# A change to a kernel

A Trainium2 kernel in raw Bass. Each change is traced through the code before it is run; then its result is given, and at the end why.

## The inputs

From the reference program:

~~~python
kernel_name = 'mk_decoder_postln_d1_seqx_r2_cdb7c6'
~~~

The reference program's inputs, by name, type and shape:

~~~text
x: float32 [4, 1024, 512]
ctx_1024: float32 [4, 1024, 512]
L0_attn_wq: float32 [512, 512]
L0_attn_bq: float32 [512]
L0_attn_wk: float32 [512, 512]
L0_attn_bk: float32 [512]
L0_attn_wv: float32 [512, 512]
L0_attn_bv: float32 [512]
L0_attn_wo: float32 [512, 512]
L0_attn_bo: float32 [512]
L0_attn_pw1: float32 [3, 256, 512]
L0_attn_pb1: float32 [3, 256]
L0_attn_pw2: float32 [3, 16, 256]
L0_attn_pb2: float32 [3, 16]
L0_attn_sw1: float32 [256, 512]
L0_attn_sb1: float32 [256]
L0_attn_sw2: float32 [3, 256]
L0_attn_sb2: float32 [3]
L0_xattn_W_Q: float32 [16, 512, 32]
L0_xattn_W_K: float32 [16, 512, 32]
L0_xattn_W_V: float32 [16, 512, 32]
L0_xattn_g_w: float32 [512, 512]
L0_xattn_g_b: float32 [512]
L0_xattn_out_w: float32 [512, 512]
L0_xattn_out_b: float32 [512]
L0_ffn_clip_x: float32 [1]
L0_ffn_clip_down: float32 [1]
L0_ffn_w_gate: float32 [1408, 512]
L0_ffn_w_up: float32 [1408, 512]
L0_ffn_w_down: float32 [512, 1408]
~~~

## The kernel

This version passes the check below. Parts that the changes do not touch are left out, as marked.

~~~python
from contextlib import ExitStack
import numpy as np
import concourse.bass as bass
from concourse import mybir
F32 = mybir.dt.float32
F16 = mybir.dt.float16
BF16 = mybir.dt.bfloat16
ALU = mybir.AluOpType
ACT = mybir.ActivationFunctionType
AXX = mybir.AxisListType.X
P = 128
B, L, D, H, HD = 4, 1024, 512, 16, 32
# ... lines 13 to 32 left out
    def wait_ge(self, sem, n):
        if n > self.past.get(id(sem), 0):
            self.past[id(sem)] = n
            self.eng.wait_ge(sem, n)
# ... lines 37 to 39 left out
        self.at, self.before, self.now, self.turn = {}, {}, [None] * n, {}
# ... lines 41 to 51 left out
    for it in plan:
# ... lines 53 to 55 left out
def timed(main, extra):
    extra = sorted(extra, key=lambda v: v[0])
    for i, step in enumerate(main):
# ... lines 59 to 63 left out
def at(first, step, fns):
    return [(first + step * i, f) for i, f in enumerate(fns)]
# ... lines 66 to 75 left out
    def sb(self, n, shape, dt):
        return self.ctx.enter_context(self.nc.sbuf_tensor(f"{self.name}_{n}", shape, dt))
# ... lines 78 to 144 left out
def attention_plan():
    flow = Flow()
    put, after = flow.put, flow.after
# ... lines 148 to 222 left out
    def maxima(u, j, qt, hf, place):
        n = min(512, (qt + 1) * P - hf * 512)
        work = ("max", u, j, qt, hf)
# ... lines 226 to 238 left out
        pe_item(M, place, work, 0.000458 * n + (0.06 if qt // 4 == hf else 0.0),
                lambda: put("DVE", work, 0.07 + 0.00104 * n, out, lambda: not u or has(("nm2", u - 1))),
                lambda: bank_ok("max") and has(("stack", u, "q", qt // 4, j), ("stack", u, "k", hf, j), "init"),
# ... lines 242 to 385 left out
                        done.add(("splitx", 0))
                put("ACT", ("splitx", 0, k), 0.95, lambda: put("DVE", ("splitx", 0, k), 1.15, lo))
                put("DVE", ("sumx", 0, k), 1.13, lambda: k == 3 and policy(0))
            elif item[0] == "masks":
                put("DVE", ("init",), 1.6, lambda: done.add("init"))
    late_half = [(j, qt, 1) for j in range(4) for qt in range(4, 8)]
    early_half = [(j, qt, 0) for j in range(4) for qt in range(8)]
    MAXES = late_half + early_half
    begin()
    bias()
    for u, (b, g) in enumerate(UNITS):
        products = [(n, hf) for hf in (1, 0) for n in "kq"]
        for i, (n, hf) in enumerate(products):
            qk(u, n, hf, [u - 2 + QSPAN * (3 * i + p) / 12 for p in range(3)])
        for i, k in enumerate(MAXES):
            maxima(u, *k, u - 1 + MSPAN * i / 48)
        steps = [(qb, j, kt) for qb in (1, 0) for kt in range(4 * qb + 4) for j in range(4)]
        for i, (qb, j, kt) in enumerate(steps):
            score(u, qb, j, kt, u + i / 48)
    for t in range(NT):
        vt(0, t, [-2 + 0.25 * t] * 3)
    for b in range(B):
        u = 4 * b
        for qb, p0, k0 in ((1, 4.1, 0), (0, 4.5, 4)):
            for k in range(4):
                res(b, qb, k, u + p0 - 0.1 + 0.01 * k)
                wo(b, qb, k, [u + p0 + 0.08 * k + 0.02 * p for p in range(3)])
        if b + 1 < B:
            for k in range(4):
                loadm(b + 1, k, 0.02 + 0.2 * b + 0.04 * k)
                loadx(b + 1, k, u + 1.2 + 0.1 * k)
            for t in range(NT):
                vt(b + 1, t, [u + 2.5 + 0.16 * t + 0.05 * p for p in range(3)])
    for i, (n, h) in enumerate((n, h) for n in (0, 1, 4, 2, 3) for h in range(2)):
        next_weight(n, h, 14.05 + 0.17 * i)
    Q.sort(key=lambda v: v[0])
    loads = sorted((v for v in W if callable(v[1])), key=lambda v: v[0])
    W[:] = sorted((v for v in W if not callable(v[1])), key=lambda v: v[0])
    def pick_pe():
        place = S[0][0] if S else LAST + 2
        if place >= LAST and pf.n == NPX:
            pf.n = NP
        while loads and loads[0][0] <= place:
            loads.pop(0)[1]()
        kept = set()
        for first in V:
            kind, ok = first[1][0][0], first[1][3]
            if kind not in kept and ok():
                V.remove(first)
                return first[1]
            kept.add(kind)
        best = None
        for stream in (S, M, Q, W):
            if stream and (best is None or stream[0][0] < best[0][0]):
                ok = stream[0][1][3]
                if ok is None or ok():
                    best = stream
        return best.pop(0)[1] if best else None
    flow.run(pick_pe)
    assert not (S or M or Q or W or V or any(flow.ready.values())), (S[:1], M[:1], Q[:1], W[:1], V[:1], flow.ready)
    num = {}
    for e in flow.order:
        for it, n in numbered(flow.order[e]).items():
            assert num.setdefault(it, n) == n or it[0] == "pol", it
    return flow.order, num, adder, dict(bk=bk, ob=ob, pf=pf, stage=stage, tmp=tmp, on=on, xt=xt)
def attention_phase(nc, A, x1d, share):
    ph = Phase(nc, "a")
    sb = ph.sb
    order, num, adder, slots = attention_plan()
    bk, ob, pf, stage, tmp, on, xt = (slots[n] for n in ("bk", "ob", "pf", "stage", "tmp", "on", "xt"))
    eps = sb("eps", [P, 1], F32)
    stageb = [sb(f"stage{i}", [P, L], F32) for i in range(2)]
    xh, xl, w1h, w1l = (t[:, :].rearrange("p (k t) -> p k t", k=4) for t in share[:4])
    halves = [t[:, i * 4 * D:(i + 1) * 4 * D].rearrange("p (k o) -> p k o", k=4) for t in share for i in range(2)]
    Wh = {n: sb(f"{n}h", [P, 4, D], F16) for n in ("wv", "wo")}
    Wl = {n: sb(f"{n}l", [P, 4, D], F16) for n in ("wv", "wo")}
    Wh["wq"], Wl["wq"] = halves[8:10]
    Wh["wk"], Wl["wk"] = sb("wkh", [P, 4, D], F16), sb("wkl", [P, 4, D], F16)
    wsum = sb("wsum", [P, 32], F32)
    xmh = sb("xmh", [P, 4, 8], F16)
    sw2, pw2 = sb("sw2", [P, 2, 3], F32), sb("pw2", [P, 6, 16], F32)
    b1 = sb("b1", [P, 8], F32)
    b2 = sb("b2", [4, 51], F32)
    bqk = sb("bqk", [P, 8], F32)
    bvT, bo = sb("bvT", [P, 4], F32), sb("bo", [P, D], F32)
# ... lines 471 to 477 stand in the diff
    tmpb = [sb(f"tmp{i}", [P, 512], F32) for i in range(2)]
    parts = {n: (sb(f"{n}ph", [P, L], F16), sb(f"{n}pl", [P, L], F16)) for n in "qk"}
    V = [sb(f"V{i}", [P, NT, D], F32) for i in range(2)]
    Pf = [sb(f"P{i}", [P, 512], F32) for i in range(NP)]
    Pf += [share[2 + i // 4][:, :].bitcast(F32)[:, 512 * (i % 4):512 * (i % 4) + 512] for i in range(NPX - NP)]
    Oh, Ol = sb("Oh", [P, 4, L], F16), sb("Ol", [P, 4, L], F16)
    onb = [sb(f"on{i}", [P, 512], F32) for i in range(2)]
    bvh, bvl = (onb[1][:, :].bitcast(F16).rearrange("p (s k m) -> p s k m", s=2, k=4)[:, i, :, :] for i in range(2))
    rb = sb("rb", [P, 512], F32)
    rinv = sb("rinv", [P, 16], F32)
    nm = sb("nm", [P, 64], F32)
    nm2 = sb("nm2", [P, 32], F32)
    nmT = sb("nmT", [32, P], F16)
    xtb = [sb(f"xt{i}", [P, D], F32) for i in range(4)]
    st, ag = sb("st", [P, 4, 6], F32), sb("ag", [P, 4, 2], F32)
    sd, rs = sb("sd", [P, 4], F32), sb("rs", [P, 4], F32)
    xm = sb("xm", [P, 4, 4], F32)
    hpre, hid = sb("hpre", [P, 8, 4], F32), sb("hid", [P, 8, 4], F32)
    lg, le, lm, hg = sb("lg", [4, 64], F32), sb("le", [4, 64], F32), sb("lm", [4, 8], F32), sb("hg", [4, 16], F32)
    hgd = sb("hgd", [4, 4, 16], F32)
    gsel, gsc = sb("gsel", [P, 4, 16], F32), sb("gsc", [P, 4, 4], F32)
    qsc, qbi = sb("qsc", [P, 4, 4], F32), sb("qbi", [P, 4, 4], F32)
    bank, obank = ph.banks("mx", 7), ph.banks("o", 1)
    wst = [V[1][:, 0:4, :], V[1][:, 4:8, :]]
    w1st = [flat(t).bitcast(F32).rearrange("p (a b) -> p a b", b=L) for t in (Oh, Ol)]
    WST = {"wk": 0, "wv": 1, "wq": 0, "wo": 1}
    x0st = [V[0][:, 2 * k:2 * k + 2, :].rearrange("p a b -> p (a b)") for k in range(4)]
    w_in = {n: ph.sem(f"{n}_in") for n in ("wk", "wq", "wv", "wo")}
    w1_in = ph.sems("w1a_in w1b_in")
    x_in, xt_in, x1_out = ph.sems("x_in0 x_in1"), ph.sems("xt_in0 xt_in1 xt_in2 xt_in3"), ph.sems("x1o0 x1o1 x1o2 x1o3")
    stack_in = {(s, n, hf, j): ph.sem(f"stack{s}{n}{hf}{j}")
                for s in range(2) for n in "kq" for hf in range(2) for j in range(4)}
    x0_in = ph.sems("x00_in x01_in x02_in x03_in")
    const_in, mask_in, neg_in = ph.sems("const_in mask_in neg_in")
    qk_mm, v_mm, max_mm, nm_mm, sc_mm, pv_mm, sum_mm, wo_mm, pol_mm = ph.sems(
        "qk_mm v_mm max_mm nm_mm sc_mm pv_mm sum_mm wo_mm pol_mm")
    w_hi, x_hi, qk_act, oc_act, p_exp, neg_act, o_hi, pol_act, sd_act, nw_hi = ph.sems(
        "w_hi x_hi qk_act oc_act p_exp neg_act o_hi pol_act sd_act nw_hi")
    w_lo, nw_lo, xm_dve, max_dve, nm2_dve, qk_lo, sum_dve, ri_dve, rr_dve, rt_dve, o_dve, wo_dve, bn_dve, ag_dve, rs_dve = ph.sems(
        "w_lo nw_lo xm_dve max_dve nm2_dve qk_lo sum_dve ri_dve rr_dve rt_dve o_dve wo_dve bn_dve ag_dve rs_dve")
    tn_dve, pol_dve, cast_dve, init_dve, ws_dve = ph.sems("tn_dve pol_dve cast_dve init_dve ws_dve")
    eps_pool, init_pool, add_pool, o_lo, res_pool = ph.sems("eps_pool init_pool add_pool o_lo res_pool")
    add_dve, x_lo, v_act, bvo_mm, bo_dve = ph.sems("add_dve x_lo v_act bvo_mm bo_dve")
    SPLITW = {it[1:]: n for it, n in num.items() if it[0] == "splitw"}
    LASTQK = num[("qk", B - 1, 3, "q", 0)]
    NCONST = 16 * 10
    emptied = {"qk": qk_act, "v": v_act, "max": max_dve, "maxend": neg_act, "sc": p_exp, "sum": rt_dve, "wo": wo_dve, "bvo": bo_dve}
    POL_EMPTIED = {1: 4, 3: 5, 9: 21}
    def bank_of(key):
        return bank[bk.at[key]]
    def stage_free(key):
        if key[0] == "m":
            return xm_dve, num[("sumx", *key[1:])]
        return (x_lo, num[("splitx", *key[1:])]) if key[0] == "x" else (nw_lo, num[("nwlo", *key[1:])])
    def after(key):
        k = bk.before[key]
        if k is None:
            return eps_pool, 0
        if k[0] == "pol":
            return pol_dve, 24 * k[1] + POL_EMPTIED[k[2]]
        return emptied[k[0]], num[k]
    def stacked(u, n, hf, j):
        return stack_in[(u % 2, n, hf, j)], 48 * (u // 2 + 1)
    def added(u, qb, j, kt):
        kind = adder[(u, qb, j)]
        return {"add.p": add_pool, "add.d": add_dve}[kind], num[(kind, u, qb, j, kt)]
    def used_up(w, u, qb, j, kt):
        w.wait_ge(pv_mm, num[("pv", u, qb, kt)])
        if kt:
            w.wait_ge(*added(u, qb, j, kt))
        else:
            w.wait_ge(sum_mm, num[("sum", u, qb)])
    def p_free(w, key):
        prior = pf.before[key]
        if prior:
            used_up(w, *prior)
        elif pf.at[key] >= NP:
            w.wait_ge(pol_mm, 4)
    def sync(sp):
        w = Passed(sp)
        for it in order["SP"]:
# ... lines 559 to 578 left out
            elif kind == "masks":
                for i, n in enumerate(("c_ident", "c_mqk", "c_mkq")):
                    sp.dma_start(xtb[i][:, 0:P], A[n]).then_inc(mask_in, 16)
# ... lines 582 to 596 left out
            elif kind == "stack":
# ... lines 598 to 603 left out
                for part, c in enumerate("hlh" if n == "q" else "hhl"):
                    sp.dma_start(dst[32 * part:32 * part + 32, j, cs], parts[n][c == "l"][32 * j:32 * j + 32, cs]
                                 ).then_inc(stack_in[(u % 2, n, hf, j)], 16)
            elif kind == "woout":
# ... lines 608 to 610 left out
                sp.dma_start(x1d[r0:r0 + P, :], xtb[xt.at[key]][:, :]).then_inc(x1_out[xt.at[key]], 16)
        for i in range(4):
            w.wait_ge(x1_out[i], 16 * xt.turn[xt.now[i]])
    def scalar(act):
        w = Passed(act)
        for it in order["ACT"]:
# ... lines 617 to 657 left out
            elif kind == "v":
# ... lines 659 to 667 left out
                act.activation(V[b % 2][:, t, :], bank_of(it)[:, :], ACT.Copy, scale=US * XS).then_inc(v_act, 1)
            elif kind == "qk":
                b, g, n, hf = key
                u = 4 * b + g
                pb, tb, cs = bank_of(it), tmpb[tmp.at[it]], slice(hf * 512, (hf + 1) * 512)
# ... lines 673 to 686 left out
                act.activation(tb[:, :], pb[:, :], ACT.Identity, bias=bias, scale=scale).then_inc(qk_act, 1)
            elif kind == "maxend":
                u = key[0]
                w.wait_ge(nm_mm, num[it])
                if u:
                    w.wait_ge(neg_in, 16 * u)
                act.activation(nmT[:, :], bank_of(it)[0:32, 0:P], ACT.Copy, scale=-1.0).then_inc(neg_act, 1)
                w.wait_ge(neg_act, num[it])
                w.wait_ge(init_pool, 6)
                act.dma_start(Qs[u % 2][96:97, :, :], nmT[:, :]).then_inc(neg_in, 16)
            elif kind == "res":
                b, qb, k = key
                i, prior = xt.at[key], xt.before[key]
                if prior:
                    w.wait_ge(x1_out[i], 16 * xt.turn[prior])
                w.wait_ge(cast_dve, 3)
                r0 = b * L + (4 * qb + k) * P
                act.dma_start(xtb[i][:, :], A["x"][r0:r0 + P, :]).then_inc(xt_in[i], 16)
            elif kind == "sc":
                u, qb, j, kt = key
                pb, off = bank_of(it), max(0, kt * P - qb * 512)
                w.wait_ge(sc_mm, num[it])
                p_free(w, key)
                act.activation(Pf[pf.at[key]][:, off:512], pb[:, off:512], ACT.Exp).then_inc(p_exp, 1)
            elif kind == "oc":
                u, qb = key
                prior = on.before[key]
                w.wait_ge(pv_mm, num[("pv", u, qb, 4 * qb + 3)])
                if prior:
                    w.wait_ge(o_lo, num[("out", *prior)])
                w.wait_ge(bvo_mm, 1)
                act.activation(onb[on.at[key]][:, :], obank[0][:, :], ACT.Copy).then_inc(oc_act, 1)
            elif kind == "out":
                u, qb = key
                b, g = UNITS[u]
                w.wait_ge(o_dve, num[it])
                if b:
                    w.wait_ge(wo_mm, num[("wo", b - 1, qb, 3)])
                else:
                    w.wait_ge(w_lo, SPLITW[("w1", 1)])
                act.activation(Oh[:, g, qb * 512:(qb + 1) * 512], onb[on.at[key]][:, :], ACT.Copy).then_inc(o_hi, 1)
            elif kind == "wonorm":
                w.wait_ge(eps_pool, 1)
                w.wait_ge(ag_dve, 4 * num[it])
                act.activation(sd[:, 0:4], ag[:, 0:4, 1], ACT.Sqrt, bias=eps[:, 0:1]).then_inc(sd_act, 1)
    def vector(dve):
        w = Passed(dve)
        for it in order["DVE"]:
            kind, key = it[0], it[1:]
            if kind == "splitw":
                n = key[0]
                w.wait_ge(w_hi, num[it])
                if n == "w1":
                    i = key[1]
                    dve.scalar_tensor_tensor(w1l[:, 2 * i:2 * i + 2, :], w1st[i], WS, w1h[:, 2 * i:2 * i + 2, :],
                                             ALU.mult, ALU.subtract).then_inc(w_lo, 1)
                else:
                    dve.scalar_tensor_tensor(Wl[n][:, :, :], wst[WST[n]], WS, Wh[n][:, :, :],
                                             ALU.mult, ALU.subtract).then_inc(w_lo, 1)
            elif kind == "splitx":
                b, k = key
                x = stageb[stage.at[("x", b, k)]][:, :] if b else x0st[k]
                w.wait_ge(x_hi, num[it])
                dve.scalar_tensor_tensor(xl[:, k, :], x, XS, xh[:, k, :], ALU.mult, ALU.subtract).then_inc(x_lo, 1)
            elif kind == "sumx":
                b, k = key
                x = stageb[stage.at[("m", b, k)]][:, :] if b else x0st[k]
                if b:
                    w.wait_ge(x_in[stage.at[("m", b, k)]], 16 * stage.turn[("m", b, k)])
                else:
                    w.wait_ge(x0_in[k], 16)
                dve.tensor_reduce(xm[:, b, k:k + 1], x, AXX, ALU.add).then_inc(xm_dve, 1)
            elif kind == "init":
                w.wait_ge(const_in, NCONST)
                bvs = bvT[:, :].unsqueeze(2).broadcast_to([P, 4, P])
                dve.tensor_scalar(bvh, bvs, XS, None, ALU.mult).then_inc(init_dve, 1)
# ... lines 763 to 770 stand in the diff
                si = stage.at[("nw", n, i)]
                wv = stageb[si][:, :].rearrange("p (k e) -> p k e", e=HD)
                w.wait_ge(x_in[si], 16 * stage.turn[("nw", n, i)])
                if i:
                    w.wait_ge(ws_dve, 2 * i)
                dve.tensor_reduce(wsum[:, :], wv, AXX, ALU.add).then_inc(ws_dve, 1)
                w.wait_ge(ws_dve, 2 * i + 1)
                dve.scalar_tensor_tensor(wv, wsum[:, :].unsqueeze(2).broadcast_to([P, 32, HD]), -1.0 / HD, wv,
                                         ALU.mult, ALU.add).then_inc(ws_dve, 1)
            elif kind == "nwlo":
                n, i = key
                si = stage.at[("nw", n, i)]
                w.wait_ge(nw_hi, num[it])
                hi, lo = (halves[2 * n + p][:, 2 * i:2 * i + 2, :] for p in range(2))
                dve.scalar_tensor_tensor(lo, stageb[si][:, :].rearrange("p (k o) -> p k o", k=2), WS, hi,
                                         ALU.mult, ALU.subtract).then_inc(nw_lo, 1)
            elif kind == "pol":
                r, i = key
                d0, (b0, b1_) = 24 * r, POLB[r]
                n, bs = b1_ - b0, slice(b0, b1_)
                lgn, len_, lmn, hgn = lg[0:n, :], le[0:n, :], lm[0:n, :], hg[0:n, :]
                if i == 0:
                    hi, lo = xmh[:, :, 2 * b0:2 * b0 + n], xmh[:, :, 2 * b0 + n:2 * b0 + 2 * n]
                    xs = xm[:, bs, :].rearrange("p b k -> p k b")
                    w.wait_ge(xm_dve, 4 * b1_)
                    dve.tensor_copy(hi, xs).then_inc(pol_dve, 1)
                    w.wait_ge(pol_dve, d0 + 1)
                    dve.tensor_tensor(lo, xs, hi, ALU.subtract).then_inc(pol_dve, 1)
                elif i == 1:
                    p3 = bank_of(it)[:, 0:64].rearrange("p (c n) -> p c n", n=8)
                    w.wait_ge(pol_mm, 3 * r + 1)
                    dve.scalar_tensor_tensor(hpre[:, :, bs], p3[:, :, 0:n], 1.0 / (L * WS),
                                             b1[:, :].unsqueeze(2).broadcast_to([P, 8, n]), ALU.mult, ALU.add
                                             ).then_inc(pol_dve, 1)
                    w.wait_ge(pol_dve, d0 + 3)
                    dve.scalar_tensor_tensor(hpre[:, :, bs], p3[:, :, n:2 * n], 1.0 / (L * WS), hpre[:, :, bs],
                                             ALU.mult, ALU.add).then_inc(pol_dve, 1)
                elif i == 3:
                    w.wait_ge(pol_mm, 3 * r + 2)
                    dve.tensor_tensor(lgn[:, 0:51], bank_of(it)[0:n, 64:115], b2[0:n, :], ALU.add).then_inc(pol_dve, 1)
                elif i == 4:
                    w.wait_ge(pol_dve, d0 + 5)
                    dve.tensor_reduce(lmn[:, 0:1], lgn[:, 0:3], AXX, ALU.max).then_inc(pol_dve, 1)
                    dve.tensor_reduce(lmn[:, 1:4], lgn[:, 3:51].rearrange("a (p h) -> a p h", p=3), AXX, ALU.max
                                      ).then_inc(pol_dve, 1)
                    w.wait_ge(pol_dve, d0 + 7)
                    dve.tensor_scalar(len_[:, 0:3], lgn[:, 0:3], lmn[:, 0:1], None, ALU.subtract).then_inc(pol_dve, 1)
                elif i == 5:
                    for p in range(3):
                        dve.tensor_scalar(len_[:, 3 + 16 * p:19 + 16 * p], lgn[:, 3 + 16 * p:19 + 16 * p],
                                          lmn[:, 1 + p:2 + p], None, ALU.subtract).then_inc(pol_dve, 1)
                elif i == 7:
                    w.wait_ge(pol_act, 2 * r + 2)
                    dve.tensor_reduce(lmn[:, 4:5], lgn[:, 0:3], AXX, ALU.add).then_inc(pol_dve, 1)
                    dve.tensor_reduce(lmn[:, 5:8], lgn[:, 3:51].rearrange("a (p h) -> a p h", p=3), AXX, ALU.add
                                      ).then_inc(pol_dve, 1)
                    w.wait_ge(pol_dve, d0 + 13)
                    dve.reciprocal(lmn[:, 0:4], lmn[:, 4:8]).then_inc(pol_dve, 1)
                elif i == 8:
                    w.wait_ge(pol_dve, d0 + 14)
                    dve.tensor_tensor(len_[:, 0:3], lgn[:, 0:3], lmn[:, 1:4], ALU.mult).then_inc(pol_dve, 1)
                    w.wait_ge(pol_dve, d0 + 15)
                    dve.tensor_scalar(len_[:, 0:3], len_[:, 0:3], lmn[:, 0:1], None, ALU.mult).then_inc(pol_dve, 1)
                    w.wait_ge(pol_dve, d0 + 16)
                    dve.tensor_scalar(hgn, lgn[:, 3:19], len_[:, 0:1], None, ALU.mult).then_inc(pol_dve, 1)
                    for p in (1, 2):
                        w.wait_ge(pol_dve, d0 + 16 + p)
                        dve.scalar_tensor_tensor(hgn, lgn[:, 3 + 16 * p:19 + 16 * p], len_[:, p:p + 1], hgn,
                                                 ALU.mult, ALU.add).then_inc(pol_dve, 1)
                    w.wait_ge(pol_dve, d0 + 19)
                    if r:
                        w.wait_ge(pol_mm, 3 * r)
                    dve.tensor_tensor(hgd[0:n, 0:n, :], hgn.unsqueeze(1).broadcast_to([n, n, 16]),
                                      identf[0:n, 0:n].unsqueeze(2).broadcast_to([n, n, 16]), ALU.mult).then_inc(pol_dve, 1)
                elif i == 9:
                    w.wait_ge(pol_mm, 3 * r + 3)
                    dve.tensor_tensor(gsel[:, 0:n, :], bank_of(it)[:, 128:128 + 16 * n].rearrange("p (b h) -> p b h", h=16),
                                      jmask[:, :].unsqueeze(1).broadcast_to([P, n, 16]), ALU.mult).then_inc(pol_dve, 1)
                elif i == 10:
                    c = HD ** -0.5
                    w.wait_ge(pol_dve, d0 + 21)
                    dve.tensor_reduce(gsc[:, bs, :], gsel[:, 0:n, :].rearrange("p b (g j) -> p b g j", g=4), AXX, ALU.add
                                      ).then_inc(pol_dve, 1)
                    w.wait_ge(pol_dve, d0 + 22)
                    dve.tensor_scalar(qsc[:, bs, :], gsc[:, bs, :], US * c, None, ALU.mult).then_inc(pol_dve, 1)
                    dve.scalar_tensor_tensor(qbi[:, bs, :], gsc[:, bs, :], c,
                                             bqk[:, 0:4].unsqueeze(1).broadcast_to([P, n, 4]), ALU.mult, ALU.mult
                                             ).then_inc(pol_dve, 1)
            elif kind == "bvo":
                w.wait_ge(bvo_mm, 1)
                dve.scalar_tensor_tensor(bo[:, :], bank_of(it)[:, :], US, bo[:, :], ALU.mult, ALU.add).then_inc(bo_dve, 1)
            elif kind == "qk":
                b, g, n, hf = key
                u, cs = 4 * b + g, slice(hf * 512, (hf + 1) * 512)
                w.wait_ge(qk_act, num[it])
                if u:
                    for j in range(4):
                        w.wait_ge(*stacked(u - 1, n, hf, j))
                dve.tensor_tensor(parts[n][1][:, cs], tmpb[tmp.at[it]][:, :], parts[n][0][:, cs], ALU.subtract
                                  ).then_inc(qk_lo, 1)
# ... lines 871 to 881 stand in the diff
                if u:
                    w.wait_ge(nm_mm, u)
                dve.tensor_reduce(nm2[:, :], nm[:, :].rearrange("p (a c) -> p a c", c=2), AXX, ALU.max).then_inc(nm2_dve, 1)
            elif kind == "add.d":
                u, qb, j, kt = key
                off = max(0, kt * P - qb * 512)
                total = Pf[pf.at[(u, qb, j, 0)]]
                w.wait_ge(p_exp, num[("sc", *key)])
                w.wait_ge(pv_mm, num[("pv", u, qb, 0)])
                if kt > 1:
                    w.wait_ge(*added(u, qb, j, kt - 1))
                dve.tensor_tensor(total[:, off:512], total[:, off:512], Pf[pf.at[key]][:, off:512], ALU.add
                                  ).then_inc(add_dve, 1)
            elif kind == "norm":
                u, qb = key
                o, n = onb[on.at[key]], num[it]
                w.wait_ge(sum_mm, n)
                dve.transpose(rb[:, :], bank_of(("sum", u, qb))[:, :]).then_inc(sum_dve, 1)
                w.wait_ge(sum_dve, n)
                dve.reciprocal(rinv[:, :], rb[:, :].rearrange("p (n r) -> p n r", r=32)[:, :, 0]).then_inc(ri_dve, 1)
                w.wait_ge(ri_dve, n)
                dve.tensor_copy(bank_of(("sum", u, qb))[:, :].rearrange("p (n r) -> p n r", r=32),
                                rinv[:, :].unsqueeze(2).broadcast_to([P, 16, 32])).then_inc(rr_dve, 1)
                w.wait_ge(rr_dve, n)
                dve.transpose(rb[:, :], bank_of(("sum", u, qb))[:, :]).then_inc(rt_dve, 1)
                w.wait_ge(rt_dve, n)
                w.wait_ge(oc_act, n)
                dve.tensor_tensor(o[:, :], o[:, :], rb[:, :], ALU.mult).then_inc(o_dve, 1)
            elif kind == "wo":
                b, qb, k = key
                y = xtb[xt.at[key]]
                w.wait_ge(res_pool, num[it])
                w.wait_ge(wo_mm, num[it])
                dve.scalar_tensor_tensor(y[:, :], bank_of(it)[:, :], US, y[:, :], ALU.mult, ALU.add).then_inc(wo_dve, 1)
                w.wait_ge(wo_dve, num[it])
                dve.bn_stats(st[:, k, :], y[:, :]).then_inc(bn_dve, 1)
                w.wait_ge(bn_dve, num[it])
                dve.bn_aggr(ag[:, k, :], st[:, k, :]).then_inc(ag_dve, 1)
            elif kind == "wonorm":
                w.wait_ge(sd_act, num[it])
                dve.reciprocal(rs[:, 0:4], sd[:, 0:4]).then_inc(rs_dve, 1)
            elif kind == "woout":
                b, qb, k = key
                y = xtb[xt.at[key]]
                w.wait_ge(rs_dve, num[("wonorm", b, qb)])
                dve.tensor_scalar(y[:, :], y[:, :], ag[:, k, 0:1], rs[:, k:k + 1], ALU.subtract, ALU.mult).then_inc(tn_dve, 1)
    def gpsimd(pool):
        w = Passed(pool)
        pool.memset(eps[:, :], EPS).then_inc(eps_pool, 1)
        w.wait_ge(eps_pool, 1)
        for i in range(2):
            w.wait_ge(init_pool, 3 * i)
            pool.memset(Qs[i][96:128, :, :], 0.0).then_inc(init_pool, 1)
            w.wait_ge(init_pool, 3 * i + 1)
            pool.memset(Ks[i][96:128, :, :], 0.0).then_inc(init_pool, 1)
            w.wait_ge(init_pool, 3 * i + 2)
            pool.memset(Ks[i][96:97, :, :], 1.0).then_inc(init_pool, 1)
        w.wait_ge(init_pool, 6)
        for it in order["POOL"]:
            kind, key = it[0], it[1:]
            if kind == "add.p":
                u, qb, j, kt = key
                off = max(0, kt * P - qb * 512)
                total = Pf[pf.at[(u, qb, j, 0)]]
                w.wait_ge(p_exp, num[("sc", *key)])
                w.wait_ge(pv_mm, num[("pv", u, qb, 0)])
                if kt > 1:
                    w.wait_ge(*added(u, qb, j, kt - 1))
                pool.tensor_tensor(total[:, off:512], total[:, off:512], Pf[pf.at[key]][:, off:512], ALU.add
                                   ).then_inc(add_pool, 1)
            elif kind == "out":
                u, qb = key
                b, g = UNITS[u]
                cs = slice(qb * 512, (qb + 1) * 512)
                w.wait_ge(o_hi, num[it])
                if b:
# ... lines 958 to 961 left out
            elif kind == "res":
# ... lines 963 to 965 left out
                pool.tensor_tensor(xtb[i][:, :], xtb[i][:, :], bo[:, :], ALU.add).then_inc(res_pool, 1)
    def tensor(pe):
# ... lines 968 to 974 left out
        for it in order["PE"]:
            name, _, part = it[0].partition(".")
            kind, key = it[0], it[1:]
            if name in ("qk", "v", "wo"):
                part = int(part) if part else 2
                work = (name, *key)
                pb = bank_of(work)
                if part == 0:
                    w.wait_ge(*after(work))
                if name == "qk":
                    b, g, n, hf = key
                    if part == 0:
                        w.wait_ge(x_lo, 4 * (b + 1))
                        w.wait_ge(w_lo, SPLITW[("w" + n,)])
                    jobs = [(p[:, k, g * P:(g + 1) * P], q[:, k, hf * 512:(hf + 1) * 512])
                            for p, q, k in mm3_jobs(Wh["w" + n], Wl["w" + n], xh, xl)]
                    product(pb[:, :], jobs, part, qk_mm)
                elif name == "v":
                    b, t = key
                    if part == 0:
                        w.wait_ge(x_lo, 4 * (b + 1))
                        w.wait_ge(w_lo, SPLITW[("wv",)])
                    jobs = [(p[:, k, t * P:(t + 1) * P], q[:, k, :]) for p, q, k in mm3_jobs(xh, xl, Wh["wv"], Wl["wv"])]
                    product(pb[:, :], jobs, part, v_mm)
                else:
                    b, qb, k = key
                    t = 4 * qb + k
                    if part == 0:
                        w.wait_ge(o_lo, num[("out", 4 * b + 3, qb)])
                        w.wait_ge(w_lo, SPLITW[("wo",)])
                    jobs = [(p[:, kk, t * P:(t + 1) * P], q[:, kk, :]) for p, q, kk in mm3_jobs(Oh, Ol, Wh["wo"], Wl["wo"])]
                    product(pb[:, :], jobs, part, wo_mm)
            elif kind == "bvo":
                pb = bank_of(it)
                w.wait_ge(*after(it))
                w.wait_ge(init_dve, 2)
                w.wait_ge(w_lo, SPLITW[("wo",)])
                for n, (p, q, k) in enumerate(mm3_jobs(bvh, bvl, Wh["wo"], Wl["wo"])):
                    m = pe.matmul(pb[:, :], p[:, k, :], q[:, k, :], start=(n == 0), stop=(n == 11))
                m.then_inc(bvo_mm, 1)
            elif kind == "pol":
                r, i = key
                b0, b1_ = POLB[r]
                n = b1_ - b0
                if i in (1, 3, 9):
                    pb = bank_of(it)
                    w.wait_ge(*after(it))
                if i == 1:
                    w.wait_ge(pol_dve, 24 * r + 2)
                    w.wait_ge(w_lo, SPLITW[("w1", 1)])
                    for c in range(8):
                        for k in range(4):
                            for ww, cols in ((w1h, 2 * n), (w1l, n)):
                                m = pe.matmul(pb[:, 8 * c:8 * c + cols], ww[:, k, c * P:(c + 1) * P],
                                              xmh[:, k, 2 * b0:2 * b0 + cols],
                                              start=(c == 0 and k == 0 and ww is w1h), stop=True, skip_group_check=True)
                    m.then_inc(pol_mm, 1)
                elif i == 3:
                    w.wait_ge(pol_act, 2 * r + 1)
                    w.wait_ge(const_in, NCONST)
                    for h2 in range(2):
                        pe.matmul(pb[0:n, 64:67], hid[:, h2, b0:b1_], sw2[:, h2, :], start=(h2 == 0), stop=(h2 == 1))
                    for p in range(3):
                        for h2 in range(2):
                            m = pe.matmul(pb[0:n, 67 + 16 * p:83 + 16 * p], hid[:, 2 + 2 * p + h2, b0:b1_],
                                          pw2[:, 2 * p + h2, :], start=(h2 == 0), stop=(h2 == 1))
                    m.then_inc(pol_mm, 1)
                elif i == 9:
                    w.wait_ge(pol_dve, 24 * r + 20)
                    pe.matmul(pb[:, 128:128 + 16 * n], ones[0:n, :], hgd[0:n, 0:n, :].rearrange("a b h -> a (b h)"),
                              start=True, stop=True).then_inc(pol_mm, 1)
            elif kind == "max":
                u, j, qt, hf = key
                s, pb, n = u % 2, bank_of(it), min(512, (qt + 1) * P - hf * 512)
                diag = qt // 4 == hf
                w.wait_ge(*after(it))
# ... lines 1051 to 1060 stand in the diff
                w.wait_ge(const_in, NCONST)
                w.wait_ge(nm2_dve, num[it])
                pe.transpose(bank_of(it)[0:32, 0:P], nm2[:, :], identf[:, :]).then_inc(nm_mm, 1)
            elif kind == "sc":
                u, qb, j, kt = key
                s, pb, off = u % 2, bank_of(it), max(0, kt * P - qb * 512)
                diag = kt >= 4 * qb
                w.wait_ge(*after(it))
                w.wait_ge(init_pool, 6)
                w.wait_ge(neg_in, 16 * (u + 1))
                m = pe.matmul(pb[:, off:512], Ks[s][:, j, kt * P:(kt + 1) * P],
                              Qs[s][:, j, qb * 512 + off:(qb + 1) * 512], start=True, stop=not diag)
                if diag:
                    m = pe.matmul(pb[:, off:off + P], identb[:, :], mkq[:, :], start=False, stop=True)
                m.then_inc(sc_mm, 1)
            elif kind == "pv":
                u, qb, kt = key
                b, g = UNITS[u]
                off, o = max(0, kt * P - qb * 512), obank[ob.at[(u, qb)]]
                prior = ob.before[(u, qb)]
                if prior:
                    w.wait_ge(oc_act, num[("oc", *prior)])
                w.wait_ge(v_act, num[("v", b, NT - 1)])
                w.wait_ge(p_exp, num[("sc", u, qb, 3, kt)])
                for j in range(4):
                    m = pe.matmul(o[32 * j:32 * j + 32, off:512], V[b % 2][:, kt, (4 * g + j) * HD:(4 * g + j + 1) * HD],
                                  Pf[pf.at[(u, qb, j, kt)]][:, off:512], start=(kt == 0), stop=(kt == 4 * qb + 3),
                                  skip_group_check=True)
                m.then_inc(pv_mm, 1)
            elif kind == "sum":
                u, qb = key
                w.wait_ge(*after(it))
                w.wait_ge(const_in, NCONST)
                for j in range(4):
                    w.wait_ge(*added(u, qb, j, 4 * qb + 3))
                for j in range(4):
                    m = pe.matmul(bank_of(it)[32 * j:32 * j + 32, :], ones[:, 0:32], Pf[pf.at[(u, qb, j, 0)]][:, :],
                                  start=True, stop=True)
                m.then_inc(sum_mm, 1)
    ph.run(sync, scalar, vector, gpsimd, tensor)
def retention_plan():
    flow = Flow()
    put, after = flow.put, flow.after
    pj = Slots(6)
    cst, xrow, yt = Slots(2), Slots(2), Slots(4)
    done, held = set(), {}
    KV, X, QG, A, R, O = [], [], [], [], [], []
    loads = []
    CAPS = {"AD": 4, "Q": 2, "G": 2, "K": 2, "V": 2, "out": 2}
    def has(*keys):
        return all(k in done for k in keys)
    def bank_ok(kind, n=1):
        return len(pj.busy) + n <= pj.n and held.get(kind, 0) + n <= CAPS.get(kind, 1)
    def take(key):
        held[key[0]] = held.get(key[0], 0) + 1
        pj.take(key)
    def give(key):
        held[key[0]] -= 1
        pj.give(key)
    def pe_item(stream, place, item, length, end, ok=None, begin=None, tail=0.25):
        stream.append((place, (item, length, end, ok, begin, tail)))
    def product(stream, places, kind, key, ok, end):
        work = (kind, *key)
        pe_item(stream, places[0], (f"{kind}.0", *key), 0.92, None, lambda: bank_ok(kind) and ok(), lambda: take(work))
        pe_item(stream, places[1], (f"{kind}.1", *key), 0.92, None)
        pe_item(stream, places[2], work, 0.92, end)
    def unit(n):
        return (*HALVES[n // 4], n % 4) if n >= 0 else None
    def was(kind, n):
        return n < 0 or has((kind, *unit(n)))
    def half_done(b, hf):
        return b < 0 or has(("R", b, hf, 3))
    def ctx(n):
        b, t = divmod(n, NT)
        def landed():
            put("ACT", ("split", b, t), 0.55, lambda: put("DVE", ("split", b, t), 0.62, split),
# ... lines 1137 to 1216 left out
        b, hf, g = u
# ... lines 1218 to 1270 left out
    for h, (b, hf) in enumerate(HALVES):
# ... lines 1272 to 1303 left out
        for it, n in numbered(flow.order[e]).items():
            assert num.setdefault(it, n) == n or (e, it[0]) == ("POOL", "S"), it
    return flow.order, num, pj
def retention_phase(nc, A, x1d, x2d, amax, share):
    ph = Phase(nc, "r")
    sb = ph.sb
# ... lines 1310 to 1312 left out
    Wh = {n: halves[2 * i] for i, n in enumerate(RNAMES)}
    Wl = {n: halves[2 * i + 1] for i, n in enumerate(RNAMES)}
# ... lines 1315 to 1370 left out
        for it in order["SP"]:
# ... lines 1372 to 1411 left out
        for it in order["ACT"]:
# ... lines 1413 to 1476 left out
    def vector(dve):
        w = Passed(dve)
        for it in order["DVE"]:
# ... lines 1480 to 1549 left out
            elif kind == "var":
# ... lines 1551 to 1557 left out
                dve.tensor_reduce(vs[:, :], sqT[:, :].rearrange("p (n r) -> p n r", r=32), AXX, ALU.add).then_inc(var_dve, 1)
# ... lines 1559 to 1591 left out
            elif kind == "am":
                b, hf, k = key
                col = (b * L + hf * 512) // P + k
                w.wait_ge(tn_dve, n)
                dve.tensor_reduce(amax[:, col:col + 1], yt[k][:, :], AXX, ALU.max, apply_absolute_value=True
# ... lines 1597 to 1600 left out
        for it in order["POOL"]:
# ... lines 1602 to 1652 left out
    def tensor(pe):
# ... lines 1654 to 1660 left out
        for it in order["PE"]:
# ... lines 1662 to 1704 left out
            elif name == "A":
# ... lines 1706 to 1712 left out
                for cc in range(4):
                    ks, cs = slice((4 * hf + cc) * P, (4 * hf + cc + 1) * P), slice(cc * P, (cc + 1) * P)
                    for s, (u, v) in enumerate(((kTh, qh), (kTh, ql), (kTl, qh))):
# ... lines 1716 to 1751 left out
def ffn_plan():
# ... lines 1753 to 1756 left out
    def staged(first, gap, step, pieces):
        return [v for i, g in enumerate(pieces) for v in at(first + step * i, gap, g)]
# ... lines 1759 to 1850 left out
    after = []
# ... lines 1852 to 1863 left out
        main, after = block(blk)
# ... lines 1865 to 1876 left out
        main, after = down(n)
# ... lines 1878 to 1882 left out
def ffn_phase(nc, A, x2d, hd, amax, out):
    ph = Phase(nc, "f")
    sb = ph.sb
# ... lines 1886 to 1894 left out
    identb, identf, ones = sb("identb", [P, P], BF16), sb("identf", [P, P], F32), sb("ones", [P, P], F32)
# ... lines 1896 to 1917 left out
    init_dve, top_dve, wm_dve, ws_dve, wr_dve, clip_dve, copy_dve, gsc_dve, h_dve, peak_dve = ph.sems(
        "init_dve top_dve wm_dve ws_dve wr_dve clip_dve copy_dve gsc_dve h_dve peak_dve")
# ... lines 1920 to 1923 left out
    COL = {"g": 0, "u": IT, "d": 2 * IT}
# ... lines 1925 to 1962 left out
        for it in plan:
# ... lines 1964 to 2001 left out
    def scalar(act):
        w = Passed(act)
        for it in plan:
# ... lines 2005 to 2008 left out
            elif kind == "magic":
                src = key[0]
                w.wait_ge(init_dve, 2)
# ... lines 2012 to 2059 left out
    def vector(dve):
        w = Passed(dve)
        for it in plan:
            kind, key, n = it[0], it[1:], num[it]
            if kind == "init":
                w.wait_ge(ident_in, 16)
                dve.tensor_copy(identb[:, :], identf[:, :]).then_inc(init_dve, 1)
                dve.memset(magic[:, :], MAGIC).then_inc(init_dve, 1)
                w.wait_ge(exp_act, 1)
                dve.tensor_scalar(scr[:, 2:4], scr[:, 0:2], 1.0, None, ALU.add).then_inc(init_dve, 1)
                w.wait_ge(init_dve, 3)
                dve.reciprocal(scr[:, 4:6], scr[:, 2:4]).then_inc(init_dve, 1)
            elif kind == "top":
# ... lines 2073 to 2076 left out
                dve.tensor_reduce(scr[:, 10 + k:11 + k], hm[:, :] if k else amax[:, :], AXX, ALU.max).then_inc(top_dve, 1)
                w.wait_ge(top_mm, 2 * k + 1)
                dve.tensor_reduce(one[:, 0:1], pb[0:1, 0:P], AXX, ALU.max).then_inc(top_dve, 1)
                w.wait_ge(top_mm, 2 * k + 2)
                w.wait_ge(init_dve, 4)
# ... lines 2082 to 2085 left out
            elif kind == "scale":
                src = key[0]
                col = COL[src[0]] + src[1]
# ... lines 2089 to 2092 left out
                dve.tensor_reduce(wm[:, col:col + 1], stg[src[0]][:, src[1], :], AXX, ALU.max, apply_absolute_value=True
                                  ).then_inc(wm_dve, 1)
                w.wait_ge(wm_dve, n)
                dve.tensor_scalar(ws[:, col:col + 1], wm[:, col:col + 1], 1.0 / QMAX, None, ALU.mult).then_inc(ws_dve, 1)
                w.wait_ge(ws_dve, n)
                dve.reciprocal(wr[:, col:col + 1], ws[:, col:col + 1]).then_inc(wr_dve, 1)
# ... lines 2099 to 2134 left out
            elif kind == "peak":
                blk, i = key
                w.wait_ge(h_dve, n)
                dve.tensor_reduce(hm[:, blk * IT + i:blk * IT + i + 1], hs[place(blk)][:, i, :], AXX, ALU.max,
# ... lines 2139 to 2170 left out
        for it in plan:
# ... lines 2172 to 2178 left out
    def tensor(pe):
        w = Passed(pe)
        for it in plan:
# ... lines 2182 to 2192 left out
            elif kind == "turn":
                src = key[0]
                w.wait_ge(cast_act, num[("cast", src)])
                w.wait_ge(init_dve, 1)
                if tr.before[src]:
                    w.wait_ge(*copied(tr.before[src]))
                for f in range(pieces(src)):
                    m = pe.transpose(tbank[tr.at[src]][:, f * P:(f + 1) * P], xqb[xq.at[src]][:, f * P:(f + 1) * P],
                                     identb[:, :])
# ... lines 2202 to 2312 left out
~~~

## The check

Each version is built for the chip and then run in the instruction-level simulator with its race detector on. The run must end, and the outputs must be finite and agree with the reference within bounds. A version can fail by a data race, a semaphore race, a deadlock, NaN or inf, wrong values, a read of memory that it has not written, or a refusal by the build. The simulator fills memory that was never written with NaN and refuses most reads of bytes that still belong to an earlier tile. The race detector takes semaphore waits and drains, with what follows from them, as order. Queue order serves between TensorE's matmuls and transposes, except in the row-tile case below; on another engine it does not order a compute instruction's write after an earlier compute instruction's read, whatever the distance. It also counts as data races, when nothing orders them, two engines on one PSUM bank and 32-partition quadrant, reads included; two matmuls from different row tiles of one tiling mode into one bank and quadrant; and two Pool instructions in which different Q7 cores both read or both write the same 16 partitions, the cores being counted from each operand's start partition. A wait on an engine's compute instruction covers its earlier compute instructions. Most reads of SBUF or PSUM bytes last written under another tensor's name are refused, padding included.

## Change 1, to the kernel above

~~~diff
--- before.py
+++ after.py
@@ -471,7 +471,7 @@
     jmask = sb("jmask", [P, 16], F32)
     identb = sb("identb", [P, P], BF16)
     identf = sb("identf", [P, P], F32)
-    mqk, mkq = sb("mqk", [P, P], BF16), sb("mkq", [P, P], BF16)
+    mqk, mkq = sb("mqk", [P, 512], F32), sb("mkq", [P, P], BF16)
     ones = sb("ones", [P, P], F32)
     Qs = [sb(f"Qs{i}", [P, 4, L], F16) for i in range(2)]
     Ks = [sb(f"Ks{i}", [P, 4, L], F16) for i in range(2)]
@@ -763,8 +763,10 @@
                 w.wait_ge(init_dve, 1)
                 dve.scalar_tensor_tensor(bvl, bvs, XS, bvh, ALU.mult, ALU.subtract).then_inc(init_dve, 1)
                 w.wait_ge(mask_in, 48)
-                for i, d in enumerate((identb, mqk, mkq)):
+                for i, d in ((0, identb), (2, mkq)):
                     dve.tensor_copy(d[:, :], xtb[i][:, 0:P]).then_inc(cast_dve, 1)
+                dve.tensor_copy(mqk[:, 384:512], xtb[1][:, 0:P]).then_inc(cast_dve, 1)
+                dve.memset(mqk[:, 0:384], 0.0).then_inc(init_dve, 1)
                 dve.memset(nm[:, :], -3e38).then_inc(init_dve, 1)
             elif kind == "nwmean":
                 n, i = key
@@ -871,11 +873,16 @@
             elif kind == "max":
                 u, j, qt, hf = key
                 n, col = min(512, (qt + 1) * P - hf * 512), (j * 8 + qt) * 2 + hf
-                w.wait_ge(init_dve, 3)
+                w.wait_ge(init_dve, 4)
+                w.wait_ge(cast_dve, 3)
                 if u:
                     w.wait_ge(nm2_dve, u)
                 w.wait_ge(max_mm, num[it])
-                dve.tensor_reduce(nm[:, col:col + 1], bank_of(it)[:, 0:n], AXX, ALU.max).then_inc(max_dve, 1)
+                if qt // 4 == hf:
+                    dve.tensor_tensor_reduce(bank_of(it)[:, 0:n], bank_of(it)[:, 0:n], mqk[:, 512 - n:512], 1.0, -3e38,
+                                             ALU.add, ALU.max, nm[:, col:col + 1]).then_inc(max_dve, 1)
+                else:
+                    dve.tensor_reduce(nm[:, col:col + 1], bank_of(it)[:, 0:n], AXX, ALU.max).then_inc(max_dve, 1)
             elif kind == "nm2":
                 u = key[0]
                 w.wait_ge(max_dve, num[("max", u, 3, 7, 0)])
@@ -1051,10 +1058,7 @@
                 w.wait_ge(*stacked(u, "q", qt // 4, j))
                 w.wait_ge(*stacked(u, "k", hf, j))
                 m = pe.matmul(pb[:, 0:n], Qs[s][0:96, j, qt * P:(qt + 1) * P], Ks[s][0:96, j, hf * 512:hf * 512 + n],
-                              start=True, stop=not diag)
-                if diag:
-                    w.wait_ge(cast_dve, 3)
-                    m = pe.matmul(pb[:, n - P:n], identb[:, :], mqk[:, :], start=False, stop=True)
+                              start=True, stop=True)
                 m.then_inc(max_mm, 1)
             elif kind == "maxend":
                 w.wait_ge(*after(it))
~~~

### Trace

1. The hunks.
 - Hunk 1: `mqk` goes from [P, 128] BF16 (256 B per partition) to [P, 512] F32 (2048 B). `mkq` is unchanged.
 - Hunk 2: the cast order becomes `identb`, `mkq`, `mqk[:, 384:512]`. `cast_dve` still ends at 3. A memset of `mqk[:, 0:384]` adds one `init_dve` increment ahead of the memset of `nm`.
 - Hunk 3: DVE "max" waits for `init_dve` 4 and `cast_dve` 3. Diagonal blocks use `tensor_tensor_reduce`, which writes back into the PSUM bank and puts its accumulator in `nm[:, col]`.
 - Hunk 4: PE "max" loses its mask matmul and its `cast_dve` wait. The first matmul now always has `stop=True`.

2. Does hunk 1 fit in SBUF? Growth is 1792 B per partition. The printed buffers other than `Pf`, in bytes:
 - `stageb` 8192, the four `wv`/`wo` halves 16384, `wk` 8192, `Qs` and `Ks` 32768, `tmpb` 4096, `parts` 8192, `V` 32768, `Oh`/`Ol` 16384, `onb` 4096, `rb` 2048, `xtb` 8192, `bo` 2048, `ones` and `identf` 1024, and about 4 KiB of small tiles. This is near 148,600 before the change.
 - `halves[8:10]` implies five `share` tiles of 8192 B, or 40,960 B, if there are no more. That gives about 189,600.
 - The Trainium skill's SBUF page leaves about 208 KiB, 212,992 B.
 - `NP` tiles of 2048 B come on top, and `NP` is defined in a left-out line. Ten tiles leave about 2.9 KB before the growth, which then fits; eleven leave about 0.9 KB, which does not. The total cannot be formed, so this stays an open risk.

3. Are the new `init_dve` counts right? In order: `bvh` 1, `bvl` 2, memset of `mqk` 3, memset of `nm` 4. "max" waits for 4, which covers both memsets. The PE "bvo" item waits for 2, still meaning `bvh` and `bvl`. All increments come from DVE in one order, so the threshold has a single meaning. No printed waiter in this phase needs the old value 3 apart from the edited one.

4. `cast_dve`: copies from `xtb[0]`, `xtb[2]`, `xtb[1]` all follow `w.wait_ge(mask_in, 48)`. The ACT "res" item overwrites `xtb[i]` only after `w.wait_ge(cast_dve, 3)`, which needs all three copies. The reordering therefore changes nothing for it. The copy and the memset write columns 384..511 and 0..383 of `mqk`, which are disjoint.

5. With PE's `cast_dve` wait gone, who orders `identb` and `mkq` for the PE? The remaining reader is "sc" with `diag`.
 - It waits for `neg_in` at `16 * (u + 1)`. That DMA follows `neg_act`, which follows `nm_mm`, which the PE transpose increments after `w.wait_ge(nm2_dve, num[it])`.
 - The DVE nm2 reduce stands behind "max" items, which waited `cast_dve` 3 and `init_dve` 4 on DVE.
 - For u = 0, the first "sc" thus starts after the casts are complete. For u = 1 and u = 15 the facts already hold. The chain replaces the removed wait.

6. Are the mask columns the same? Before, the mask went onto `pb[:, n - P:n]`. Now `mqk[:, 512 - n:512]` is aligned with `pb[:, 0:n]`.
 - qt=0, hf=0: n=128, slice 384:512, all mask.
 - qt=2, hf=0: n=384, slice 128:512. Zeros cover output columns 0..255 and the mask 256..383, which is n-128..n-1.
 - qt=3: n=512, slice 0:512, mask at 384..511.
 - qt=4, hf=1: n=640-512=128. qt=7, hf=1: n=512.
 - qt=4..7 with hf=0 has qt//4=1, so it is not diagonal, n=512, plain reduce.
 
 The PE's `diag` and DVE's `qt // 4 == hf` are the same test. `identb.T @ mqk` was `mqk` itself, so rows remain queries and columns keys. The F32 copy can only be nearer to the DRAM constant than BF16.

7. Is the reduction the same value? The op adds with scale 1.0, then takes the maximum from a start of -3e38. Every row has an unmasked entry on or below the diagonal, so the maximum is an ordinary score. The accumulator goes to a [P, 1] F32 column. The argument order (scale, start, op0, op1, accumulator) is consistent with the call's shape; its signature is not printed.

8. Operand legality: output and in0 are F32 in PSUM, in1 is F32 in SBUF. The skill's PSUM page allows a VectorE instruction one tensor input from PSUM and writes of 4-byte dtypes, and both hold. n ≤ 512 F32 stays in one bank. Only one tensor input is in SBUF, so the different-quadrant hang does not arise. In-place use has identical patterns, so each element is read before its own write.

9. The new PSUM write: can it meet another engine on the bank?
 - DVE waits `w.wait_ge(max_mm, num[it])`, behind this bank's matmul. That matmul waited `after(it)`, behind the bank's previous reader. All older accesses by ACT, DVE or PE are thus ordered before the write.
 - Afterwards the next user waits `emptied["max"]`, which is `max_dve` at `num[k]`, incremented by this very instruction. That wait covers its write as well as its read.
 - The next product begins with `start=True`, so the DVE data is overwritten where that product writes, and the bank's written bits follow the new matmul.

10. `nm` and `mqk` hazards: for u = 0, the columns are written after `init_dve` 4. For u ≥ 1, `w.wait_ge(nm2_dve, u)` puts the earlier reader first. The nm2 reduce waits for `max_dve` at ("max", u, 3, 7, 0), the last item of `early_half`, covering all 48. `mqk` is never rewritten. All its bytes are written under its own name before the first read, as steps 3 and 4 show.

11. Could the added waits block? "init" precedes every "max" on DVE, since `maxima` requires "init" done. Its increments depend on `const_in` and `mask_in`, not on a max item. PE finishing the first diagonal product earlier only fills its bank. No cycle forms.

12. Weighing: counts, mask alignment, ordering and operand rules all close. The riskiest new access is the DVE write into the max bank, closed by `w.wait_ge(max_mm, num[it])` before it and `max_dve` in `emptied` after it. What remains is the unseen `NP` against 1792 B of growth, and the unprinted builder signature. The expectation is a pass, with a space refusal as the main alternative.

Verdict before the run: it passes the check (chance of passing: 77 in 100).

### Result

The version passed the check.

## Why change 1 passed

A near version read memory that it had not written, or went out of bounds:

~~~text
RuntimeError: Attempt to read data for sbuf tensor a_tmpx (id: 22) accessed memory that's uninitialized
~~~

From that version to this one:

~~~diff
--- before.py
+++ after.py
@@ -463,5 +463,4 @@
     Wh["wk"], Wl["wk"] = sb("wkh", [P, 4, D], F16), sb("wkl", [P, 4, D], F16)
     wsum = sb("wsum", [P, 32], F32)
-    tmpx = sb("tmpx", [P, 512], F32)
     xmh = sb("xmh", [P, 4, 8], F16)
     sw2, pw2 = sb("sw2", [P, 2, 3], F32), sb("pw2", [P, 6, 16], F32)
@@ -473,5 +472,5 @@
     identb = sb("identb", [P, P], BF16)
     identf = sb("identf", [P, P], F32)
-    mqk, mkq = sb("mqk", [P, P], BF16), sb("mkq", [P, P], BF16)
+    mqk, mkq = sb("mqk", [P, 512], F32), sb("mkq", [P, P], BF16)
     ones = sb("ones", [P, P], F32)
     Qs = [sb(f"Qs{i}", [P, 4, L], F16) for i in range(2)]
@@ -765,6 +764,8 @@
                 dve.scalar_tensor_tensor(bvl, bvs, XS, bvh, ALU.mult, ALU.subtract).then_inc(init_dve, 1)
                 w.wait_ge(mask_in, 48)
-                for i, d in enumerate((identb, mqk, mkq)):
+                for i, d in ((0, identb), (2, mkq)):
                     dve.tensor_copy(d[:, :], xtb[i][:, 0:P]).then_inc(cast_dve, 1)
+                dve.tensor_copy(mqk[:, 384:512], xtb[1][:, 0:P]).then_inc(cast_dve, 1)
+                dve.memset(mqk[:, 0:384], 0.0).then_inc(init_dve, 1)
                 dve.memset(nm[:, :], -3e38).then_inc(init_dve, 1)
             elif kind == "nwmean":
@@ -873,9 +874,14 @@
                 u, j, qt, hf = key
                 n, col = min(512, (qt + 1) * P - hf * 512), (j * 8 + qt) * 2 + hf
-                w.wait_ge(init_dve, 3)
+                w.wait_ge(init_dve, 4)
+                w.wait_ge(cast_dve, 3)
                 if u:
                     w.wait_ge(nm2_dve, u)
                 w.wait_ge(max_mm, num[it])
-                dve.tensor_tensor_reduce(tmpx[:, 0:n], bank_of(it)[:, 0:n], tmpx[:, 0:n], 1.0, -3e38, ALU.add, ALU.max, nm[:, col:col + 1]).then_inc(max_dve, 1)
+                if qt // 4 == hf:
+                    dve.tensor_tensor_reduce(bank_of(it)[:, 0:n], bank_of(it)[:, 0:n], mqk[:, 512 - n:512], 1.0, -3e38,
+                                             ALU.add, ALU.max, nm[:, col:col + 1]).then_inc(max_dve, 1)
+                else:
+                    dve.tensor_reduce(nm[:, col:col + 1], bank_of(it)[:, 0:n], AXX, ALU.max).then_inc(max_dve, 1)
             elif kind == "nm2":
                 u = key[0]
@@ -1053,8 +1059,5 @@
                 w.wait_ge(*stacked(u, "k", hf, j))
                 m = pe.matmul(pb[:, 0:n], Qs[s][0:96, j, qt * P:(qt + 1) * P], Ks[s][0:96, j, hf * 512:hf * 512 + n],
-                              start=True, stop=not diag)
-                if diag:
-                    w.wait_ge(cast_dve, 3)
-                    m = pe.matmul(pb[:, n - P:n], identb[:, :], mqk[:, :], start=False, stop=True)
+                              start=True, stop=True)
                 m.then_inc(max_mm, 1)
             elif kind == "maxend":
~~~

The easiest place to break was the new second input of `tensor_tensor_reduce`. The mask now enters on DVE, so all of `mqk[:, 512 - n:512]` must be written under that name; for n = 512 this is columns 0..511. `dve.tensor_copy(mqk[:, 384:512], xtb[1][:, 0:P])` and `dve.memset(mqk[:, 0:384], 0.0)` cover exactly those columns. `w.wait_ge(init_dve, 4)` and `w.wait_ge(cast_dve, 3)` put both writes before the first read.

The near version shows what this prevents. It passed `tmpx[:, 0:n]` as both output and second input, and no printed line writes `tmpx` first. The message names `a_tmpx` as uninitialized. Its first "max" item is the likely reader; the message gives no instruction. The deciding rule is the check's: a VectorE instruction may not read never-written bytes.

The mask stays aligned: n = 128 takes 384:512 and n = 384 takes 128:512, so the last 128 output columns get the mask. The output now lands in the PSUM bank. There `w.wait_ge(max_mm, num[it])` orders it after the matmul, and `"max": max_dve` in `emptied` holds back the bank's next user. By the PSUM page, one PSUM tensor input and a 4-byte write are legal.

On a chip. No chip run of this version is shown, and a pass in the simulator leaves that open.

The trace in hindsight. The forecast was right. Step 10 decided it ("All its bytes are written under its own name before the first read"), resting on steps 3 and 4, with step 6 for the slices and step 9 for the bank. Recounted: `mqk` grows by 2048 - 256 = 1792 B, and 16 + 32 = 48 max items per unit end at ("max", u, 3, 7, 0). Two doubts rested on unprinted matter: `NP` in step 2 and the builder's signature in step 7. The pass settles both for this build: the space suffices, and the argument order is accepted with right values.

To carry over. When a mask moves from a matmul into a two-input VectorE reduction, check that every column of the new SBUF operand, for the widest slice, is written and waited for before the first read, and that the PSUM write-back lies between the matmul's wait and the bank's release.
